# A change to a kernel

A Trainium2 kernel in Tile. Each change is traced through the code before it is run; then its result is given, and at the end why.

## The inputs

From the reference program:

~~~python
kernel_name = 'mk_decoder_preln_d2_seqx_r4_3b2358'
~~~

The reference program's inputs, by name, type and shape:

~~~text
x: float32 [16, 112, 512]
ctx_2048: float32 [16, 375, 512]
mask_BxSx4224_bf0: bool [16, 112, 1056]
L0_attn_weight_qkv: float32 [768, 512]
L0_attn_weight_proj: float32 [512, 512]
L0_xattn_ln_w: float32 [512]
L0_xattn_ln_b: float32 [512]
L0_xattn_wq: float32 [2048, 512]
L0_xattn_wq_scale: float32 []
L0_xattn_q_in_scale: float32 [512]
L0_xattn_wqx: float32 [2048, 512]
L0_xattn_wqx_scale: float32 []
L0_xattn_qx_in_scale: float32 [512]
L0_xattn_wk: float32 [1024, 512]
L0_xattn_wk_scale: float32 []
L0_xattn_k_in_scale: float32 [512]
L0_xattn_wv: float32 [1024, 512]
L0_xattn_wv_scale: float32 []
L0_xattn_v_in_scale: float32 [512]
L0_xattn_w_kv_x: float32 [2048, 512]
L0_xattn_qln_w: float32 [128]
L0_xattn_qln_b: float32 [128]
L0_xattn_kln_w: float32 [128]
L0_xattn_kln_b: float32 [128]
L0_xattn_qxln_w: float32 [128]
L0_xattn_qxln_b: float32 [128]
L0_xattn_kxln_w: float32 [128]
L0_xattn_kxln_b: float32 [128]
L0_xattn_wproj: float32 [512, 4096]
L0_xattn_proj_w_scale: float32 []
L0_xattn_proj_in_scale: float32 []
L0_xattn_proj_smooth: float32 [4096]
L0_ffn_gate_w: float32 [512, 8]
L0_ffn_w1: float32 [8, 512, 448]
L0_ffn_w2: float32 [8, 448, 512]
L0_ffn_w3: float32 [8, 512, 448]
L0_ffn_sw1: float32 [512, 448]
L0_ffn_sw2: float32 [448, 512]
L0_ffn_sw3: float32 [512, 448]
L0_ffn_expert_bias: float32 [8]
L1_attn_Wq: float32 [512, 512]
L1_attn_bq: float32 [512]
L1_attn_Wk: float32 [512, 512]
L1_attn_bk: float32 [512]
L1_attn_Wv: float32 [512, 512]
L1_attn_bv: float32 [512]
L1_attn_Wo: float32 [512, 512]
L1_attn_bo: float32 [512]
L1_xattn_wq: float32 [512, 512]
L1_xattn_wk: float32 [512, 512]
L1_xattn_wv: float32 [512, 512]
L1_xattn_wo: float32 [512, 512]
L1_ffn_W_up: float32 [2048, 512]
L1_ffn_W_gate: float32 [2048, 512]
L1_ffn_W_down: float32 [512, 2048]
~~~

## The kernel

This version passes the check below. Parts that the changes do not touch are left out, as marked.

~~~python
import math
from contextlib import ExitStack, contextmanager
import concourse.bass as bass
import concourse.tile as tile
from concourse import mybir
from concourse._compat import with_exitstack
from concourse.masks import make_identity
F32 = mybir.dt.float32
F32R = mybir.dt.float32r
BF16 = mybir.dt.bfloat16
U16 = mybir.dt.uint16
I32 = mybir.dt.int32
# ... lines 13 to 17 left out
P = 128
B, S, D = 16, 112, 512
SC = 375
CC = 125
NCH = 3
KC = D // P
# ... lines 24 to 26 left out
E, HID = 8, 448
HC = 112
MOE_WIDTHS = (KC * HID, KC * HID, 4 * D)
MT = (2 * B * S + E * (P - 1)) // P
# ... lines 31 to 33 left out
EPS = 1e-5
# ... lines 35 to 42 left out
class Ctx:
    @contextmanager
    def stage(self, name, **banks):
        pool = lambda n, **kw: self.tc.tile_pool(name=n, bufs=1, reuse_waits="tile", **kw)
        with pool(f"ps_{name}", space=PSUM) as self.psum, pool(name) as wk:
            self.banks = banks
            yield wk
def chunks(slot, at, c, n, rows=P):
    return slot[:rows, at : at + c * n].rearrange("p (c n) -> p c n", c=c)
def new_piece(k, what, dt=F32):
    return k.wpool.tile([P, PIECE], dt, tag="w", name=f"w_{what}", bufs=PIECES)
def load_piece(k, what, src):
    piece = new_piece(k, what)
    k.nc.sync.dma_start(out=piece[:, : src.shape[-1]], in_=src)
    return piece
def load_pieces(k, what, src, widths):
    pieces, at = [], 0
# ... lines 60 to 63 left out
def row_stats(k, rows, t):
    nc, n = k.nc, len(rows)
    st = k.small.tile([t, n, 6], F32, tag="bn_st", name="bn_st")
    mv = k.small.tile([t, n, 2], F32, tag="bn_mv", name="bn_mv")
    rs = k.small.tile([t, n], F32, tag="bn_rs", name="bn_rs")
# ... lines 69 to 73 left out
def normalize(k, dst, src, mv, rs, i):
    k.nc.vector.tensor_scalar(
        dst, src, mv[:, i, 0:1], rs[:, i : i + 1], ALU.subtract, ALU.mult
    )
def transposed(k, src, t):
    ps = k.psum.tile([P, KC, t], F32, tag="tr", name="ps_xt", bufs=k.banks["tr"])
    for c in range(KC):
        k.nc.tensor.transpose(ps[:, c, :], src[:, c * P : (c + 1) * P], k.ident[:t, :t])
    return ps
def block_xt(k, wk, rows, t):
    nc = k.nc
    xt = wk.tile([P, KC, len(rows) * t], F32, tag="xt", name="xt", bufs=1)
    mv, rs = row_stats(k, rows, t)
    for i, r in enumerate(rows):
        xn = wk.tile([t, D], F32, tag="xn", name="xn", bufs=2)
# ... lines 89 to 91 left out
class NarrowQuad:
    def __init__(self, k, wk, t, q, keys, v, dst, scale):
        self.k, self.wk, self.t, self.q, self.keys, self.v = k, wk, t, q, keys, v
        self.dst, self.scale = dst, scale
    def scores(self):
        k, nc, t, wk = self.k, self.k.nc, self.t, self.wk
        ps = k.psum.tile([t, 4, 512], F32, tag="quad", name="ps_s", bufs=1)
# ... lines 99 to 115 left out
        self.pr = []
        for r in range(4):
            sums = k.small.tile([t, 4], F32, tag="nq_s", name="nq_s")
            pr = wk.tile([t, 4, t], F32, tag="pr", name="pr", bufs=6)
            for j in range(4):
                nc.scalar.activation(
                    pr[:, j, :], ps[:, j, r * t : (r + 1) * t], AF.Exp, bias=mx[:, j, r : r + 1],
                    scale=self.scale, accum_out=sums[:, j : j + 1],
# ... lines 124 to 127 left out
    def transpose_probs(self, r):
        k, nc, t = self.k, self.k.nc, self.t
        ps = k.psum.tile([t, 4, t], F32, tag="tr", name="ps_pt", bufs=1)
        for j in range(4):
            nc.tensor.transpose(ps[:, j, :], self.pr[r][:, j, :], k.ident[:t, :t])
        self.pt = self.wk.tile([t, 4, t], F32, tag="ptt", name="ptt", bufs=2)
        nc.scalar.copy(self.pt, ps)
    def values(self, r):
        k, nc, t = self.k, self.k.nc, self.t
        if r == 0:
            self.av = k.psum.tile([P, 4, t], F32, tag="acc", name="ps_av", bufs=1)
        for j in range(4):
            nc.tensor.matmul(
                self.av[32 * j : 32 * j + 32, r, :], self.v(r, j), self.pt[:, j, :],
                start=True, stop=True,
            )
        if r == 3:
            nc.vector.tensor_copy(self.dst, self.av)
def narrow_attention(k, blocks):
    for step in blocks[0].before():
        step()
    todo, after = [], []
    for i, block in enumerate(blocks):
        todo += blocks[i + 1].before() if i + 1 < len(blocks) else []
        for group in range(block.groups):
            share = -(-len(todo) // (block.groups - group))
            quad = block.quad(group)
            quad.scores()
            for r in range(4):
                for _ in range(share // 4 + (r < share % 4)):
                    if todo:
                        todo.pop(0)()
                if r == 0 and after:
                    after.pop(0)()
                quad.transpose_probs(r)
                quad.values(r)
            after.append(lambda block=block, group=group: block.after(group))
    after.pop(0)()
# ... lines 166 to 176 left out
def out_rows(k, at, w, i, t, nk=KC):
    po = k.psum.tile([t, D], F32, tag="mm", name="ps_o", bufs=k.banks["mm"])
# ... lines 179 to 183 left out
class Attn0Block:
    def __init__(self, k, wk, first, groups):
        self.k, self.wk, self.first, self.groups = k, wk, first, groups
        self.rows = chunks(new_piece(k, "rows"), 0, GB, D)
        for i in range(groups):
            n = first + i
            k.nc.scalar.dma_start(
                out=self.rows[:, i, :], in_=k.a["x_sb"][n * P : (n + 1) * P, :]
            )
        self.rows = [self.rows[:, i, :] for i in range(groups)]
        self.at = {}
    def before(self):
        k, wk, nc, n = self.k, self.wk, self.k.nc, self.groups * P
        w0, w1, _ = k.weights["attn0"]
# ... lines 198 to 204 left out
        def wide(dst, w):
            ps = k.psum.tile([P, 512], F32, tag="mm", name="ps_q", bufs=2)
            for c in range(KC):
                nc.tensor.matmul(ps[:, :n], w[:, c], self.xt[:, c, :n], start=c == 0, stop=c == 3)
            nc.vector.tensor_copy(dst, ps[:, :n])
        def queries(g):
            wide(self.qt[:, g, :n], wq[:, :, g * P : (g + 1) * P])
        def values(i):
            pv = k.psum.tile([P, P], F32, tag="mm", name="ps_v", bufs=2)
            for c in range(KC):
                nc.tensor.matmul(
                    pv, self.xt[:, c, i * P : (i + 1) * P], wv[:, c, :], start=c == 0, stop=c == 3
                )
            nc.scalar.copy(self.vn[:, i, :], pv)
        return (
            [start, lambda: wide(self.kt[:, :n], wkk)]
            + [lambda g=g: queries(g) for g in range(4)]
            + [lambda i=i: values(i) for i in range(self.groups)]
            + ([lambda: first_weights(k, wk)] if self.first == GB else [])
        )
    def quad(self, i):
        self.at[i] = self.wk.tile([P, KC, P], F32, tag="at", name="at", bufs=2)
        tok = slice(i * P, (i + 1) * P)
# ... lines 228 to 231 left out
    def after(self, i):
        k, n = self.k, self.first + i
        po = out_rows(k, self.at[i], chunks(k.weights["attn0"][2], 0, KC, 512), 0, P)
        k.nc.vector.tensor_tensor(self.rows[i], self.rows[i], po, ALU.add)
        k.nc.sync.dma_start(out=k.x_dram[n * P : (n + 1) * P, :], in_=self.rows[i])
        last = n == B * S // P - 1
        for m in ([n - 1] if n else []) + ([n] if last else []):
            k.nc.sync.dma_start(
                out=k.x[m * P // B : (m + 1) * P // B],
# ... lines 241 to 247 stand in the diff
        mask = causal_mask(k, wk, P)
        m3 = mask.rearrange("p (a b) -> p a b", b=16)
        nc.gpsimd.affine_select(
            out=m3, in_=m3, pattern=[[16, 8], [0, 16]], compare_op=ALU.is_ge, fill=NEG,
            base=15, channel_multiplier=-1,
        )
        mask_to_bf(k, wk, mask)
        narrow_attention(
            k, [Attn0Block(k, wk, i, min(GB, total - i)) for i in range(0, total, GB)]
        )
def scaled_shift(k, dst, src, at):
    k.nc.scalar.activation(
        dst, src, AF.Identity, bias=k.vec[:, at + 1 : at + 2], scale=k.vec[:, at : at + 1]
    )
def rsqrt(k, dst, src, scale, bias):
    nc, n = k.nc, src.free_size()
    nc.gpsimd.tensor_scalar(dst, src, scale, bias, ALU.mult, ALU.add)
# ... lines 265 to 275 stand in the diff
    nc.vector.tensor_tensor(t, y, m, ALU.add)
    nc.gpsimd.tensor_tensor(dst, t, m, ALU.subtract)
class Weights:
    PARTS = {
        "self": (
            (0, 0, 512, 0, True), (1, 0, 256, 4, True), (1, 1024, 256, 8, False),
            (2, 0, 512, None, False),
        ),
        "cross": ((0, 0, 512, 12, True), (1, 0, 512, None, False)),
    }
    def __init__(self, k, what, q, wk):
        self.parts, self.raw = self.PARTS[what], 2 if what == "cross" and q else 3
        src = k.a[f"{what}_w"][q].rearrange("p (m n) -> p m n", n=PIECE)
        if what == "cross":
# ... lines 290 to 302 stand in the diff
        n = heads.shape[1]
        mean = k.small.tile([P, 16], F32, tag="w_mean", name="w_mean")[:, :n]
# ... lines 305 to 327 stand in the diff
def two_parts(k, out, lhs, w, first=True, last=True):
    n = w[0].shape[1]
    for c in range(n):
        for i in range(2):
            k.nc.tensor.matmul(
# ... lines 333 to 377 stand in the diff
        for i in (1, 2):
            two_parts(k, pkv[:, 2 * i - 2 : 2 * i, :], lambda c: xq[:, i, c, :], self.w.get(i))
        self.v = wk.tile([S, 2, P], F32, tag="v", name="v", bufs=4)
        sq = wk.tile([S, 6, P], F32, tag="sq", name="sq", bufs=1)
        var = k.small.tile([S, 6], F32, tag="su_v", name="su_v")
        self.qk = wk.tile([S, 6, P], F32, tag="qk", name="qk", bufs=2)
        nc.scalar.activation(sq[:, :4], pq, AF.Square)
        nc.vector.tensor_reduce(var[:, :4], sq[:, :4], AX.X, ALU.add)
        nc.scalar.activation(sq[:, 4:], pkv[:, :2, :], AF.Square)
        nc.vector.tensor_reduce(var[:, 4:], sq[:, 4:], AX.X, ALU.add)
        rsqrt(k, var, var, 1.0 / P, EPS)
        for at, n, ps in ((0, 4, pq), (4, 2, pkv[:, :2, :])):
            nc.vector.tensor_tensor(
                self.qk[:, at : at + n], ps, bc(var[:, at : at + n].unsqueeze(2), [S, n, P]),
                ALU.mult,
            )
        nc.scalar.copy(self.v, pkv[:, 2:, :])
    def transpose(self):
        k, wk, nc = self.k, self.wk, self.k.nc
# ... lines 397 to 417 stand in the diff
            nc.scalar.activation(
                self.pr[:, h, :], ps[:, h, :], AF.Exp, bias=mx[:, h : h + 1], scale=scale,
                accum_out=sums[:, h : h + 1],
            )
        nc.vector.reciprocal(sums, sums)
# ... lines 423 to 436 stand in the diff
                start=True, stop=True,
            )
        self.o = smooth_fp8(k, wk, av, 4 * self.q)
# ... lines 440 to 446 stand in the diff
    o = wk.tile([P, 4, S], F32R, tag="r8_o", name="r8_o", bufs=2)
# ... lines 448 to 454 stand in the diff
    order, then = [], 0
    for b in range(B):
        order.append((0, b))
        while then < (b - 2) * 11 // 13:
            order.append((1, then))
            then += 1
    order += [(1, b) for b in range(then, B)]
# ... lines 462 to 500 stand in the diff
    mx = k.small.tile([t, 1], F32, tag="ex_m", name="ex_m", bufs=4)
    nc.vector.tensor_reduce(mx, src, AX.X, ALU.max)
    nc.vector.tensor_scalar(mx, mx, -scale, None, ALU.mult)
    nc.scalar.activation(dst, src, AF.Exp, bias=mx, scale=scale, accum_out=sums)
class CrossUnit:
    def __init__(self, k, wk, q, b, w):
        self.k, self.wk, self.q, self.b, self.w = k, wk, q, b, w
        self.xq = wk.tile([P, KC, S], F32R, tag="xq", name="xq", bufs=2)
        k.nc.sync.dma_start(out=self.xq.bitcast(F32), in_=k.xx_dram[b])
        self.ct = wk.tile([P, KC, SC], F32, tag="ct", name="ct", bufs=2)
        k.nc.sync.dma_start(out=self.ct, in_=k.a["ctx_t"][b])
    def normed(self, dst, src):
        k, nc = self.k, self.k.nc
        t, n = src.shape[:2]
        sq = self.wk.tile([P, 4, P], F32, tag="sq", name="sq", bufs=2)[:t, :n]
        var = k.small.tile([P, n], F32, tag=f"cu_v{n}", name="cu_v")[:t]
        nc.scalar.activation(sq, src, AF.Square)
        nc.vector.tensor_reduce(var, sq, AX.X, ALU.add)
        rsqrt(k, var, var, 1.0 / P, EPS)
        nc.vector.tensor_tensor(dst, src, bc(var.unsqueeze(2), [t, n, P]), ALU.mult)
    def queries(self):
        k, wk = self.k, self.wk
        pq = k.psum.tile([S, 4, P], F32, tag="mm", name="ps_q", bufs=3)
        two_parts(k, pq, lambda c: self.xq[:, c, :], self.w.get(0))
        self.qn = wk.tile([S, 4, P], F32, tag="qn", name="qn", bufs=1)
        self.normed(self.qn, pq)
    def keys_values(self, ch):
        k, wk, nc = self.k, self.wk, self.k.nc
        w = chunks(self.w.kv, 0, KC, 512)
        if ch == 0:
            self.kn = wk.tile([CC, NCH, 2, P], F32, tag="kn", name="kn", bufs=1)
            self.vn = wk.tile([CC, NCH, 2, P], F32, tag="vn", name="vn", bufs=2)
        pkv = k.psum.tile([CC, 4, P], F32, tag="mm", name="ps_kv", bufs=3)
        for c in range(KC):
            nc.tensor.matmul(
                pkv, self.ct[:, c, ch * CC : (ch + 1) * CC], w[:, c, :], start=c == 0, stop=c == 3
            )
        self.normed(self.kn[:, ch], pkv[:, 0:2, :])
        nc.scalar.copy(self.vn[:, ch], pkv[:, 2:4, :])
    def transpose(self):
        k, wk, nc = self.k, self.wk, self.k.nc
        self.qt = wk.tile([P, 4, S], F32, tag="qt", name="qt", bufs=2)
        ps = k.psum.tile([P, 4, S], F32, tag="tr", name="ps_t", bufs=2)
        for h in range(4):
            nc.tensor.transpose(ps[:, h, :], self.qn[:, h, :], k.ident[:S, :S])
        scaled_shift(k, self.qt, ps, V_QXLN)
        self.kt = wk.tile([P, 2, SC], F32, tag="kt", name="kt", bufs=2)
        for g in range(2):
            ps = k.psum.tile([P, NCH, CC], F32, tag="tr", name="ps_t", bufs=2)
            for ch in range(NCH):
                nc.tensor.transpose(ps[:, ch, :], self.kn[:, ch, g, :], k.ident[:CC, :CC])
            scaled_shift(k, self.kt[:, g, :], ps.rearrange("p a b -> p (a b)"), V_KXLN)
    def scores(self, heads):
        k, wk, nc = self.k, self.wk, self.k.nc
        if heads[0] == 0:
            self.pr = wk.tile([S, 4, SC], F32, tag="pr", name="pr", bufs=2)
        sums = k.small.tile([S, 2], F32, tag="cx_s", name="cx_s")
        for i, h in enumerate(heads):
            ps = k.psum.tile([S, SC], F32, tag="sc", name="ps_s", bufs=2)
            nc.tensor.matmul(ps, self.qt[:, h, :], self.kt[:, h // 2, :], start=True, stop=True)
            exp_rows(k, self.pr[:, h, :], ps, 1.0 / math.sqrt(P), sums[:, i : i + 1])
        nc.vector.reciprocal(sums, sums)
        for i, h in enumerate(heads):
            pr = self.pr[:, h, :]
            nc.vector.tensor_scalar(pr, pr, sums[:, i : i + 1], None, ALU.mult)
    def transpose_probs(self):
        k, wk, nc = self.k, self.wk, self.k.nc
        self.pt = wk.tile([CC, NCH, 4, S], F32, tag="pt", name="pt", bufs=2)
        for ch in range(NCH):
            ps = k.psum.tile([CC, 4, S], F32, tag="tr", name="ps_pt", bufs=2)
            for h in range(4):
                nc.tensor.transpose(
                    ps[:, h, :], self.pr[:, h, ch * CC : (ch + 1) * CC], k.ident[:S, :S]
                )
            nc.scalar.copy(self.pt[:, ch], ps)
    def values(self):
        k, wk, nc = self.k, self.wk, self.k.nc
        av = k.psum.tile([P, 4, S], F32, tag="sc", name="ps_av", bufs=2)
        for g in range(2):
            for ch in range(NCH):
                nc.tensor.matmul(
                    av[:, 2 * g : 2 * g + 2, :], self.vn[:, ch, g, :],
                    self.pt[:, ch, 2 * g : 2 * g + 2, :], start=ch == 0, stop=ch == NCH - 1,
                )
        self.o = smooth_fp8(k, wk, av, 16 + 4 * self.q)
    def output(self):
        add_output(self.k, self.b, self.o, self.w.get(1))
def stage_fp8_cross(k):
    with k.stage("s2b", mm=3, tr=2, sc=2, acc=1) as wk:
        units = []
        for n in range(4 * B + 2):
            q, b = divmod(n, B)
            new = last = None
            if q < 4:
                if b == 0:
                    w = k.next_w
                new = CrossUnit(k, wk, q, b, w)
                units.append(new)
                new.queries()
                new.keys_values(0)
            if 0 < n <= 4 * B:
                last = units[n - 1]
                last.scores((0, 1))
            if new:
                new.keys_values(1)
            if last:
                last.scores((2, 3))
            if new:
                new.keys_values(2)
            if last:
                last.transpose_probs()
            if n > 1:
                units[n - 2].output()
            if last:
                last.values()
# ... lines 616 to 622 stand in the diff
    nc = k.nc
    gw = wk.tile([P, KC, E], F32, tag="gw", name="gw")
    nc.sync.dma_start(out=gw, in_=k.a["L0_ffn_gate_w"].rearrange("(c p) e -> p c e", p=P))
    bias = wk.tile([S, E], F32, tag="gbias", name="gbias")
    nc.sync.dma_start(out=bias, in_=k.a["gate_bias"].partition_broadcast(S))
    sh = [S, B, E]
    new = lambda n: wk.tile(sh, F32, tag=n, name=n)
    one = lambda n: wk.tile([S, B], F32, tag=n, name=n)
    io, s, bs, c = (new(f"g_{n}") for n in ("io", "s", "bs", "c"))
    m, d = one("g_m"), one("g_d")
# ... lines 633 to 636 left out
    ps = k.psum.tile(sh, F32, tag="acc", name="ps_g", bufs=1)
# ... lines 638 to 645 left out
    nc.vector.tensor_tensor(s, ps, wide(m), ALU.subtract)
# ... lines 647 to 649 left out
    nc.vector.tensor_tensor(s, s, wide(d), ALU.mult)
    nc.vector.tensor_tensor(bs, s, bc(bias.unsqueeze(1), sh), ALU.add)
    hot, gate = [], []
    for i in range(2):
        nc.vector.tensor_reduce(m, bs, AX.X, ALU.max)
        nc.vector.tensor_tensor(c, bs, wide(m), ALU.is_equal)
        nc.vector.scalar_tensor_tensor(c, c, -64.0, io, ALU.mult, ALU.add)
        nc.vector.tensor_reduce(d, c, AX.X, ALU.min)
        eq, g = new(f"g_eq{i}"), one(f"g_g{i}")
        nc.vector.tensor_tensor(eq, c, wide(d), ALU.is_equal)
        if i == 0:
            nc.vector.scalar_tensor_tensor(bs, eq, NEG, bs, ALU.mult, ALU.add)
        nc.vector.tensor_tensor(c, s, eq, ALU.mult)
        nc.vector.tensor_reduce(g, c, AX.X, ALU.add)
        hot.append(eq)
        gate.append(g)
    return hot, gate
def prefix(k, wk, x, n, tag):
    step, i = 1, 0
    while step < n:
        y = wk.tile(list(x.shape), F32, tag=f"{tag}{i % 2}", name=tag)
        k.nc.vector.tensor_copy(y[:, :step], x[:, :step])
        k.nc.vector.tensor_tensor(y[:, step:], x[:, step:], x[:, : n - step], ALU.add)
        x, step, i = y, 2 * step, i + 1
    return x
def routes(k, wk, hot, gate):
    nc = k.nc
    sh = [S, B, E]
    new = lambda n, shape, dt=F32: wk.tile(shape, dt, tag=n, name=n)
    sel = new("g_c", sh)
    nc.vector.tensor_tensor(sel, hot[0], hot[1], ALU.add)
    lower, ones = new("lower", [S, S]), new("ones", [S, S])
# ... lines 682 to 686 left out
    within = k.psum.tile(sh, F32, tag="acc", name="ps_w", bufs=1)
    nc.tensor.matmul(within, lower, sel, start=True, stop=True)
    rank = new("g_s", sh)
    nc.vector.tensor_copy(rank, within)
    per_b = k.psum.tile(sh, F32, tag="acc", name="ps_b", bufs=1)
    nc.tensor.matmul(per_b, ones, sel, start=True, stop=True)
    tot = new("g_tot", sh)
# ... lines 694 to 696 left out
    steps = new("g_st", [S, B])
# ... lines 698 to 700 left out
    over = new("g_over", [S, E, B])
# ... lines 702 to 705 left out
    nt = new("g_nt", [S, E])
    nc.vector.tensor_reduce(nt, over, AX.X, ALU.add)
    end = prefix(k, wk, nt, E, "g_end")
    first = new("g_first", [S, E])
    nc.vector.tensor_tensor(first, end, nt, ALU.subtract)
    tiles = new("g_ti", [S, MT])
    nc.gpsimd.iota(
        tiles, pattern=[[1, MT]], base=0, channel_multiplier=0, allow_small_or_imprecise_dtypes=True
    )
    past = new("g_past", [1, MT, E])
# ... lines 716 to 718 left out
    exp_f, exp_i = new("g_ef", [1, MT]), new("g_ei", [1, MT], I32)
    nc.vector.tensor_reduce(exp_f, past, AX.X, ALU.add)
    nc.vector.tensor_scalar(exp_i, exp_f, E - 1.0, None, ALU.min)
    lane = new("g_lane", [S, P])
# ... lines 723 to 725 left out
    token = new("g_tok", [S, B])
# ... lines 727 to 729 left out
    tab = k.psum.tile([P, 2, MT], F32, tag="acc", name="ps_tab", bufs=1)
    slots = []
    for i in range(2):
        r, f, t, pos = (new(f"g_{n}{i}", [S, B]) for n in "rftp")
        w = new("g_bs", sh)
# ... lines 735 to 742 left out
        slot = new(f"g_slot{i}", [S, B], I32)
        nc.vector.scalar_tensor_tensor(slot, t, float(P), pos, ALU.mult, ALU.add)
        slots.append(slot)
        what = new(f"g_what", [S, B, 2, MT])
        at = what[:, :, 0, :]
# ... lines 748 to 778 left out
def shared_expert(k, wk, xt, g):
# ... lines 780 to 783 left out
    for f in range(4):
        cols = slice(f * HC, (f + 1) * HC)
        p1 = k.psum.tile([HC, NT], F32, tag="sc", name="ps_1", bufs=2)
        p3 = k.psum.tile([HC, NT], F32, tag="mm", name="ps_3", bufs=3)
# ... lines 788 to 797 left out
        po = k.psum.tile([S, D], F32, tag="mm", name="ps_o", bufs=3)
# ... lines 799 to 810 left out
    p1 = k.psum.tile([P, HID], F32, tag="sc", name="ps_1", bufs=2)
    p3 = k.psum.tile([P, HID], F32, tag="mm", name="ps_3", bufs=3)
# ... lines 813 to 818 left out
    nc.scalar.activation(sl, p1, AF.Silu, scale=gate)
# ... lines 820 to 824 left out
    ps = k.psum.tile([HC, 4, P], F32, tag="tr", name="ps_ht", bufs=2)
# ... lines 826 to 829 left out
    po = k.psum.tile([P, D], F32, tag="mm", name="ps_y", bufs=3)
# ... lines 831 to 835 left out
def stage_moe(k):
    nc = k.nc
    with k.stage("s3", mm=3, tr=2, sc=2, acc=1) as wk:
        xt = wk.tile([P, KC, B * S], F32, tag="xts", name="xts")
        for g in range(NB):
            rows = [k.x[:, g * GB + i, :] for i in range(GB)]
            mv, rs = row_stats(k, rows, S)
            for i in range(GB):
                b = g * GB + i
                xn = wk.tile([P, D], F32, tag="row", name="xn", bufs=5)[:S]
# ... lines 846 to 849 left out
        idx, weight, slots, expert = routes(k, wk, hot, gate)
        for g in range(NB // 2):
            shared_expert(k, wk, xt, g)
        for j in range(MT):
            e = nc.sync.value_load(expert[:, j : j + 1], min_val=0, max_val=E - 1)
            src = k.a["moe_w"][bass.ds(e, 1)].rearrange("o p n -> (o p) n")
# ... lines 856 to 863 left out
        for what in ("attn1", "cross1"):
# ... lines 865 to 870 left out
class Attn1Block:
    def __init__(self, k, wk, g, rows):
        self.k, self.wk, self.g, self.groups, self.bias = k, wk, g, GB, rows
        self.at = {}
    def before(self):
        k, wk, nc = self.k, self.wk, self.k.nc
# ... lines 877 to 886 left out
            ps = k.psum.tile([P, NT], F32, tag="mm", name="ps_q", bufs=2)
# ... lines 888 to 895 left out
        def values(i):
            self.vn[i] = wk.tile([S, D], F32, tag="vn", name="vn", bufs=7)
            pv = out_rows(k, self.xt, wv, i, S)
            nc.vector.tensor_tensor(self.vn[i], pv, self.bias[:, 0, :], ALU.add)
# ... lines 900 to 906 left out
        self.at[i] = self.wk.tile([P, KC, S], F32, tag="at", name="at", bufs=2)
# ... lines 908 to 924 left out
def stage_cross1(k):
    nc = k.nc
    wq, wkk, wv, wo = (chunks(w, 0, KC, D) for w in k.weights["cross1"])
    scale = 1.0 / math.sqrt(D)
    with k.stage("s5", mm=3, tr=2, sc=2, acc=1) as wk:
        k.ternary.scales(wk)
        todo = [(q, m) for q in (0, 1) for m in range(3)]
        for g in range(NB):
# ... lines 933 to 937 left out
                    pp = k.psum.tile([P, NT], F32, tag="mm", name="ps_p", bufs=3)
# ... lines 939 to 944 left out
            for i in range(GB):
# ... lines 946 to 957 left out
                ps = k.psum.tile([S, SC + S], F32, tag="sc", name="ps_s", bufs=2)
# ... lines 959 to 966 left out
                pr = wk.tile([S, SC + S], F32, tag="pr", name="pr", bufs=2)
# ... lines 968 to 971 left out
                pt = k.psum.tile([CC, 4, S], F32, tag="tr", name="ps_pt", bufs=2)
# ... lines 973 to 980 left out
                av = k.psum.tile([P, KC, S], F32, tag="acc", name="ps_av", bufs=1)
                for f in range(KC):
                    cols = slice(f * P, (f + 1) * P)
# ... lines 984 to 990 left out
                at = wk.tile([P, KC, S], F32, tag="at", name="at", bufs=2)
# ... lines 992 to 994 left out
class Ternary:
    def __init__(self, k, pool):
        self.k, self.w = k, {}
        self.sums = pool.tile([P, 3, FQ], F32, tag="t_sums", name="t_sums")
        self.s = pool.tile([P, 3], F32, tag="t_s", name="t_s")
        self.half = pool.tile([P, 2, 3], F32, tag="t_half", name="t_half")
    def part(self, q, m):
        return self.k.a["ffn_w"][q][:, PIECE * m : PIECE * (m + 1)]
# ... lines 1003 to 1012 left out
        pt = self.k.psum.tile([P, 3], F32, tag="acc", name="ps_tot", bufs=1)
# ... lines 1014 to 1026 left out
def halves(k, hi, lo, x):
    k.nc.scalar.copy(hi, x)
    k.nc.vector.tensor_tensor(lo, x, hi.bitcast(F32), ALU.subtract)
def stage_ffn(k):
    nc, t = k.nc, k.ternary
    with k.stage("s6", mm=3, tr=2, sc=2, acc=1) as wk:
        todo = [(q, m) for q in (2, 3) for m in range(3)]
        for g in range(NB):
            rows = [k.x[:, g * GB + i, :] for i in range(GB)]
            xt = wk.tile([P, 2, KC, NT], F32R, tag="xt", name="xt", bufs=2)
            mv, rs = row_stats(k, rows, S)
            for i, r in enumerate(rows):
                xn = wk.tile([S, D], F32, tag="xn", name="xn", bufs=2)
                normalize(k, xn, r, mv, rs, i)
                ps = k.psum.tile([P, KC, S], F32, tag="sc", name="ps_xt", bufs=2)
                for c in range(KC):
                    nc.tensor.transpose(ps[:, c, :], xn[:, c * P : (c + 1) * P], k.ident[:S, :S])
                tok = slice(i * S, (i + 1) * S)
                halves(k, xt[:, 0, :, tok], xt[:, 1, :, tok], ps)
            out = [
                k.psum.tile([S, D], F32, tag="mm" if i < 3 else "acc", name="ps_o", bufs=3 if i < 3 else 1)
                for i in range(GB)
            ]
            def down(n, h):
                q, f = divmod(n, 4)
                wd = chunks(t.w[q, 2], 0, 4, D)
                for i in range(GB):
                    for part in range(2):
                        nc.tensor.matmul(
                            out[i], h[:, part, i * S : (i + 1) * S], wd[:, f, :],
                            start=n == 0 and part == 0, stop=n == 4 * FQ - 1 and part == 1,
                        )
            for n in range(4 * FQ):
                q, f = divmod(n, 4)
                if todo and f == 0:
                    for m in range(3):
                        w = wk.tile([P, 2048], F32, tag="tern", name="tern", bufs=2)
                        t.load(wk, *todo.pop(0), w)
                cols = slice(f * P, (f + 1) * P)
                pu = k.psum.tile([P, NT], F32, tag="sc", name="ps_u", bufs=2)
                pg = k.psum.tile([P, NT], F32, tag="tr", name="ps_g", bufs=2)
                for m, pp in enumerate((pu, pg)):
                    w = chunks(t.w[q, m], 0, KC, 512)
                    for c in range(KC):
                        for part in range(2):
                            nc.tensor.matmul(
                                pp, w[:, c, cols], xt[:, part, c, :],
                                start=c == 0 and part == 0, stop=c == 3 and part == 1,
                            )
                sl = wk.tile([P, NT], F32, tag="sl", name="sl", bufs=2)
                nc.scalar.activation(sl, pu, AF.Silu, scale=t.s[:, 0:1])
                hf = wk.tile([P, NT], F32, tag="hf", name="hf", bufs=2)
                nc.vector.scalar_tensor_tensor(hf, pg, t.s[:, 1:2], sl, ALU.mult, ALU.mult)
# ... lines 1080 to 1085 left out
            for i in range(GB):
                b = g * GB + i
                xo = wk.tile([S, D], F32, tag="xo", name="xo", bufs=2)
                nc.vector.scalar_tensor_tensor(
                    xo, out[i], t.s[:S, 2:3], k.x[:, b, :], ALU.mult, ALU.add
                )
                nc.sync.dma_start(out=k.out[b], in_=xo)
STAGES = (
# ... lines 1094 to 1097 left out
def program(ctx: ExitStack, tc: tile.TileContext, a, out):
    nc = tc.nc
    k = Ctx()
    k.tc, k.nc, k.a, k.out, k.weights = tc, nc, a, out, {}
    const = ctx.enter_context(tc.tile_pool(name="const", bufs=1))
    k.wpool = ctx.enter_context(tc.tile_pool(name="weights", bufs=1))
    k.small = ctx.enter_context(tc.tile_pool(name="small", bufs=3))
    dram = ctx.enter_context(tc.tile_pool(name="dram", bufs=1, space=DRAM))
    k.x_dram = dram.tile([B * S, D], F32, tag="x_dram", name="x_dram")
    k.xn_dram = dram.tile([B * S, D], F32, tag="xn_dram", name="xn_dram")
    k.y_dram = dram.tile([MT * P, D], F32, tag="y_dram", name="y_dram")
    k.xq_dram = dram.tile([B, P, 3, KC, S], F32, tag="xq_dram", name="xq_dram")
    k.yx_dram = dram.tile([B, P, KC, S], BF16, tag="yx_dram", name="yx_dram")
# ... lines 1111 to 1123 left out
    k.c_proj = const.tile([P, 1], F32, tag="c_proj", name="c_proj")
    nc.vector.tensor_tensor(
        k.c_proj, k.scal[:, S_PIN : S_PIN + 1], k.scal[:, S_PW : S_PW + 1], ALU.mult
    )
    k.ternary = Ternary(k, const)
    k.x = const.tile([P, B, D], F32, tag="x", name="x")[:S]
    k.minus_half = const.tile([P, 1], F32, tag="mhalf", name="mhalf")
    nc.gpsimd.memset(k.minus_half, -0.5)
    k.q_gain, k.q_bias, k.w_cols = (
        const.tile([P, 16], F32, tag=n, name=n) for n in ("q_gain", "q_bias", "w_cols")
    )
    four = lambda v: v.rearrange("p (v c) -> p v c", v=4)
    for dst, at in ((k.q_gain, V_LNW), (k.q_bias, V_LNB)):
        row = bc(k.vec[:, at : at + KC].unsqueeze(1), [P, 4, KC])
        nc.vector.tensor_tensor(four(dst), four(k.r_ins), row, ALU.mult)
    nc.vector.tensor_tensor(
        four(k.w_cols), four(k.vec[:, V_INS : V_INS + 16]),
        bc(k.scal[:, S_WQ : S_WQ + 4].unsqueeze(2), [P, 4, KC]), ALU.mult,
    )
    k.weights["attn0"] = load_pieces(k, "attn0", a["attn0_w"], (2048, 1024, 2048))
    for stage in STAGES:
        stage(k)
def laid_out(i):
    import numpy as np
    c = np.ascontiguousarray
    def kxm(w):
        n, kk = w.shape
        return w.T.reshape(kk // P, P, n).transpose(1, 0, 2)
    def pack(*parts):
        return np.concatenate([w.reshape(P, -1) for w in parts], axis=1)
    qkv = i["L0_attn_weight_qkv"].reshape(4, 192, D)
    q0, k0, v0 = (qkv[:, lo:hi].reshape(-1, D) for lo, hi in ((0, 128), (128, 160), (160, 192)))
    q0 = q0.reshape(4, 4, 32, D).transpose(1, 0, 2, 3).reshape(D, D)
    o0 = i["L0_attn_weight_proj"].reshape(D, 4, 4, 32).transpose(0, 2, 1, 3).reshape(D, D)
# ... lines 1158 to 1167 left out
    def cross_w(q):
        kv = np.concatenate([four(wkv[:1024], q), four(wkv[1024:], q)])
        at = 2048 + 512 * q
        return pack(kxm(four(i["L0_xattn_wqx"], q)), kxm(kv), kxm(wproj[:, at : at + 512]))
    def ffn_w(q):
        return pack(kxm(four(up, q)), kxm(four(gate, q)), kxm(down[:, 512 * q : 512 * (q + 1)]))
    cols = [i["L0_xattn_ln_w"], i["L0_xattn_ln_b"]]
    cols += [i[f"L0_xattn_{n}_in_scale"] for n in ("q", "k", "v", "qx")]
    cols += [i[f"L0_xattn_{n}ln_{x}"] for n in ("q", "k", "qx", "kx") for x in "wb"]
    cols += [i["L0_xattn_proj_smooth"], i["L1_attn_bq"], i["L1_attn_bk"]]
    scalars = ("wq_scale", "wk_scale", "wv_scale", "wqx_scale", "proj_in_scale", "proj_w_scale")
    got = {
        "x_sb": i["x"].transpose(1, 0, 2).reshape(B * S, D),
# ... lines 1181 to 1186 left out
        "vecs": np.concatenate([v.reshape(-1, P).T for v in cols], axis=1),
# ... lines 1188 to 1191 left out
    for what, names in (("attn1", "attn_W"), ("cross1", "xattn_w")):
        got[f"{what}_w"] = np.stack([kxm(i[f"L1_{names}{n}"]).reshape(P, -1) for n in "qkvo"])
    def expert_w(w1, w3, w2):
        w2 = np.pad(w2.reshape(4, HC, D).transpose(1, 0, 2), ((0, P - HC), (0, 0), (0, 0)))
# ... lines 1196 to 1201 left out
def kernel(**inputs):
# ... lines 1203 to 1205 left out
    arrays = laid_out({n: np.asarray(v) for n, v in inputs.items()})
# ... lines 1207 to 1211 left out
    out = nc.dram_tensor("out", (B, S, D), F32, kind="ExternalOutput").ap()
# ... lines 1213 to 1216 left out
~~~

## The check

Each version is built for the chip and then run in the instruction-level simulator with its race detector on. The run must end, and the outputs must be finite and agree with the reference within bounds. A version can fail by a data race, a semaphore race, a deadlock, NaN or inf, wrong values, a read of memory that it has not written, or a refusal by the build. The simulator fills memory that was never written with NaN and refuses most reads of bytes that still belong to an earlier tile. Tile gives a tile its slot at its first write; tiles of one tag take their slots in the order in which the code first writes them, while other ready work may be reordered; a deadlock over slots is found when the kernel is built.

## Change 1, to the kernel above

~~~diff
--- before.py
+++ after.py
@@ -241,7 +241,7 @@
                 in_=k.x_dram[m * P : (m + 1) * P, :].rearrange("(s b) d -> s b d", b=B),
             )
 def first_weights(k, wk):
-    k.next_w = [Weights(k, "self", 0, wk)]
+    k.next_w = [Weights(k, "self", 0, wk).step(12)]
 def stage_attn0(k):
     nc, total = k.nc, B * S // P
     with k.stage("s1", mm=2, tr=1, acc=1, quad=4) as wk:
@@ -265,11 +265,11 @@
     nc.gpsimd.tensor_tensor(
         dst, dst, bc(k.minus_half[: dst.shape[0]], [dst.shape[0], n]), ALU.pow
     )
-def round_fp8(k, wk, y, dst):
+def round_fp8(k, wk, y, dst, tag="r8"):
     nc = k.nc
     n = y.shape[1]
-    m = wk.tile([P, n, S], BF16, tag="r8_m", name="r8_m", bufs=2)
-    t = wk.tile([P, n, S], BF16, tag="r8_t", name="r8_t", bufs=2)
+    m = wk.tile([P, n, S], BF16, tag=f"{tag}_m", name="r8_m", bufs=2)
+    t = wk.tile([P, n, S], BF16, tag=f"{tag}_t", name="r8_t", bufs=2)
     nc.vector.tensor_scalar(y, y, FP8_MAX, -FP8_MAX, ALU.min, ALU.max)
     nc.vector.tensor_scalar(m.bitcast(U16), y.bitcast(U16), 0x7F80, None, ALU.bitwise_and)
     nc.vector.tensor_scalar(m, m, 2.0**-6, 1.5 * 2.0**4, ALU.max, ALU.mult)
@@ -290,13 +290,21 @@
             self.kv = load_piece(k, "kv", src[:, 1])
             for c in range(4):
                 self.center(k, self.kv[:, 512 * c : 512 * c + 256])
-        self.hi, self.lo = [], []
+        self.hi, self.lo, self.todo = {}, {}, []
         for n, m in enumerate((0, 2) if what == "cross" else range(3)):
-            self.hi.append(new_piece(k, what, F32R))
-            self.lo.append(new_piece(k, what, F32R))
             for part in self.parts:
                 if part[0] == n:
-                    self.part(k, wk, src[:, m], *part)
+                    for first in range(0, 4 * part[2], 512):
+                        self.todo.append(
+                            (n, lambda m=m, part=part, first=first: self.part(
+                                k, wk, what, src[:, m], first, *part
+                            ))
+                        )
+    def step(self, count, pieces=3):
+        while count and self.todo and self.todo[0][0] < pieces:
+            self.todo.pop(0)[1]()
+            count -= 1
+        return self
     @staticmethod
     def center(k, w):
         nc, heads = k.nc, w.rearrange("p (h d) -> p h d", d=P)
@@ -305,23 +313,22 @@
         nc.vector.tensor_reduce(mean, heads, AX.X, ALU.add)
         nc.vector.tensor_scalar(mean, mean, 1.0 / P, None, ALU.mult)
         nc.vector.tensor_tensor(heads, heads, bc(mean.unsqueeze(2), [P, n, P]), ALU.subtract)
-    def part(self, k, wk, src, n, at, width, scale, centered):
+    def part(self, k, wk, what, src, first, n, at, width, scale, centered):
         nc = k.nc
-        for first in range(0, 4 * width, 512):
-            raw = wk.tile([P, 512], F32, tag="raw", name="raw", bufs=self.raw)
-            cols = slice(at + first, at + first + 512)
-            nc.sync.dma_start(out=raw, in_=src[:, cols])
-            for i in range(0, 512, width):
-                c = (first + i) // width
-                col = k.c_proj if scale is None else k.w_cols[:, scale + c : scale + c + 1]
-                nc.scalar.activation(
-                    raw[:, i : i + width], raw[:, i : i + width], AF.Copy, scale=col
-                )
-            if centered:
-                self.center(k, raw)
-            hi, lo = self.hi[n][:, cols], self.lo[n][:, cols]
-            nc.scalar.copy(hi, raw)
-            nc.gpsimd.tensor_tensor(lo, raw, hi.bitcast(F32), ALU.subtract)
+        if n not in self.hi:
+            self.hi[n], self.lo[n] = new_piece(k, what, F32R), new_piece(k, what, F32R)
+        raw = wk.tile([P, 512], F32, tag="raw", name="raw", bufs=self.raw)
+        cols = slice(at + first, at + first + 512)
+        nc.sync.dma_start(out=raw, in_=src[:, cols])
+        for i in range(0, 512, width):
+            c = (first + i) // width
+            col = k.c_proj if scale is None else k.w_cols[:, scale + c : scale + c + 1]
+            nc.scalar.activation(raw[:, i : i + width], raw[:, i : i + width], AF.Copy, scale=col)
+        if centered:
+            self.center(k, raw)
+        hi, lo = self.hi[n][:, cols], self.lo[n][:, cols]
+        nc.scalar.copy(hi, raw)
+        nc.gpsimd.tensor_tensor(lo, raw, hi.bitcast(F32), ALU.subtract)
     def get(self, part):
         n, at, width = self.parts[part][:3]
         return [chunks(w, at, 4, width) for w in (self.hi[n], self.lo[n])]
@@ -333,45 +340,58 @@
                 out, lhs(c), w[i][:, c, :], start=first and c == 0 and i == 0,
                 stop=last and c == n - 1 and i == 1,
             )
-def quantize(k, wk, b):
-    nc = k.nc
-    x = k.x[:, b, :]
-    st = k.small.tile([S, 6], F32, tag="qz_st", name="qz_st")
-    mv = k.small.tile([S, 2], F32, tag="qz_mv", name="qz_mv")
-    rs = k.small.tile([S, 1], F32, tag="qz_rs", name="qz_rs")
-    nc.vector.bn_stats(st, x)
-    nc.vector.bn_aggr(mv, st)
-    rsqrt(k, rs, mv[:, 1:2], 1.0 + EPS, EPS * EPS)
-    xn = wk.tile([S, D], F32, tag="xn", name="xn", bufs=2)
-    nc.vector.tensor_scalar(xn, x, mv[:, 0:1], rs, ALU.subtract, ALU.mult)
-    ps = transposed(k, xn, S)
-    xq = wk.tile([P, 3, KC, S], F32R, tag="xq", name="xq", bufs=3)
-    for first, n in ((0, 2), (2, 1), (3, 1)):
-        y = wk.tile([P, n * KC, S], BF16, tag="r8_y", name="r8_y", bufs=3)
-        for i in range(n * KC):
-            at = KC * first + i
-            nc.scalar.activation(
-                y[:, i, :], ps[:, i % KC, :], AF.Identity, bias=k.q_bias[:, at : at + 1],
-                scale=k.q_gain[:, at : at + 1],
-            )
-        if first < 3:
+class Quantized:
+    def __init__(self, k, wk, b):
+        self.k, self.wk, self.b = k, wk, b
+    def normalize(self):
+        k, nc = self.k, self.k.nc
+        x = k.x[:, self.b, :]
+        st = k.small.tile([S, 6], F32, tag="qz_st", name="qz_st")
+        mv = k.small.tile([S, 2], F32, tag="qz_mv", name="qz_mv")
+        rs = k.small.tile([S, 1], F32, tag="qz_rs", name="qz_rs")
+        nc.vector.bn_stats(st, x)
+        nc.vector.bn_aggr(mv, st)
+        rsqrt(k, rs, mv[:, 1:2], 1.0 + EPS, EPS * EPS)
+        self.xn = self.wk.tile([S, D], F32, tag="xn", name="xn", bufs=1)
+        nc.vector.tensor_scalar(self.xn, x, mv[:, 0:1], rs, ALU.subtract, ALU.mult)
+    def scaled(self):
+        k, wk, nc = self.k, self.wk, self.k.nc
+        ps = transposed(k, self.xn, S)
+        self.y = []
+        for first, n in ((0, 2), (2, 1), (3, 1)):
+            y = wk.tile([P, n * KC, S], BF16, tag=f"y_{first}", name="y", bufs=1)
+            for i in range(n * KC):
+                at = KC * first + i
+                nc.scalar.activation(
+                    y[:, i, :], ps[:, i % KC, :], AF.Identity, bias=k.q_bias[:, at : at + 1],
+                    scale=k.q_gain[:, at : at + 1],
+                )
+            self.y.append(y)
+        nc.sync.dma_start(out=k.yx_dram[self.b], in_=y)
+    def rounded(self):
+        k, wk = self.k, self.wk
+        xq = wk.tile([P, 3, KC, S], F32R, tag="xq", name="xq", bufs=2)
+        for first, n in ((0, 2), (2, 1)):
             to = xq[:, first : first + n].rearrange("p v c s -> p (v c) s")
-            round_fp8(k, wk, y, to)
-        else:
-            nc.sync.dma_start(out=k.yx_dram[b], in_=y)
-    nc.sync.dma_start(out=k.xq_dram[b], in_=xq.bitcast(F32))
+            round_fp8(k, wk, self.y[first // 2], to, "q8")
+        k.nc.sync.dma_start(out=k.xq_dram[self.b], in_=xq.bitcast(F32))
+        return xq
+def quantized(k, wk, b):
+    xq = wk.tile([P, 3, KC, S], F32R, tag="xq_again", name="xq", bufs=2)
+    k.nc.sync.dma_start(out=xq.bitcast(F32), in_=k.xq_dram[b])
     return xq
 def quantize_cross(k, wk, b):
-    y = wk.tile([P, KC, S], BF16, tag="r8_y", name="r8_y", bufs=3)
+    y = wk.tile([P, KC, S], BF16, tag="r8_y", name="r8_y", bufs=2)
     k.nc.sync.dma_start(out=y, in_=k.yx_dram[b])
-    xq = wk.tile([P, KC, S], F32, tag="xqx", name="xqx", bufs=2)
+    xq = wk.tile([P, KC, S], F32, tag="xqx", name="xqx", bufs=1)
     round_fp8(k, wk, y, xq)
     k.nc.sync.dma_start(out=k.xx_dram[b], in_=xq)
 class SelfUnit:
-    def __init__(self, k, wk, q, b, w, xq):
-        self.k, self.wk, self.q, self.b, self.w, self.xq = k, wk, q, b, w, xq
-    def project(self):
-        k, wk, nc, xq = self.k, self.wk, self.k.nc, self.xq
+    def __init__(self, k, wk, q, b):
+        self.k, self.wk, self.q, self.b = k, wk, q, b
+    def project(self, w, xq):
+        k, wk, nc = self.k, self.wk, self.k.nc
+        self.w = w
         pq = k.psum.tile([S, 4, P], F32, tag="mm", name="ps_q", bufs=3)
         two_parts(k, pq, lambda c: xq[:, 0, c, :], self.w.get(0))
         pkv = k.psum.tile([S, 4, P], F32, tag="mm", name="ps_kv", bufs=3)
@@ -397,21 +417,21 @@
         self.qt = wk.tile([P, 4, S], F32, tag="qt", name="qt", bufs=2)
         self.kt = wk.tile([P, 2, S], F32, tag="kt", name="kt", bufs=2)
         for dst, h0, n, at in ((self.qt, 0, 4, V_QLN), (self.kt, 4, 2, V_KLN)):
-            ps = k.psum.tile([P, n, S], F32, tag="tr", name="ps_t", bufs=2)
+            ps = k.psum.tile([P, n, S], F32, tag="sc", name="ps_t", bufs=k.banks["sc"])
             for h in range(n):
                 nc.tensor.transpose(ps[:, h, :], self.qk[:, h0 + h, :], k.ident[:S, :S])
             scaled_shift(k, dst, ps, at)
     def scores(self):
         k, wk, nc = self.k, self.wk, self.k.nc
         scale = 1.0 / math.sqrt(P)
-        ps = k.psum.tile([S, 4, S], F32, tag="sc", name="ps_s", bufs=2)
+        ps = k.psum.tile([S, 4, S], F32, tag="sc", name="ps_s", bufs=k.banks["sc"])
         for h in range(4):
             nc.tensor.matmul(
                 ps[:, h, :], self.qt[:, h, :], self.kt[:, h // 2, :], start=True, stop=True
             )
         mx = k.small.tile([S, 4], F32, tag="su_m", name="su_m")
         sums = k.small.tile([S, 4], F32, tag="su_s", name="su_s")
-        self.pr = wk.tile([S, 4, S], F32, tag="pr", name="pr", bufs=3)
+        self.pr = wk.tile([S, 4, S], F32, tag="pr", name="pr", bufs=2)
         nc.vector.tensor_reduce(mx, ps, AX.X, ALU.max)
         nc.vector.tensor_scalar(mx, mx, -scale, None, ALU.mult)
         for h in range(4):
@@ -423,14 +443,14 @@
         nc.gpsimd.tensor_tensor(self.pr, self.pr, bc(sums.unsqueeze(2), [S, 4, S]), ALU.mult)
     def transpose_probs(self):
         k, wk, nc = self.k, self.wk, self.k.nc
-        ps = k.psum.tile([S, 4, S], F32, tag="tr", name="ps_pt", bufs=2)
+        ps = k.psum.tile([S, 4, S], F32, tag="sc", name="ps_pt", bufs=k.banks["sc"])
         for h in range(4):
             nc.tensor.transpose(ps[:, h, :], self.pr[:, h, :], k.ident[:S, :S])
         self.pt = wk.tile([S, 4, S], F32, tag="pt", name="pt", bufs=2)
         nc.scalar.copy(self.pt, ps)
     def values(self):
         k, wk, nc = self.k, self.wk, self.k.nc
-        av = k.psum.tile([P, 4, S], F32, tag="sc", name="ps_av", bufs=2)
+        av = k.psum.tile([P, 4, S], F32, tag="sc", name="ps_av", bufs=k.banks["sc"])
         for g in range(2):
             nc.tensor.matmul(
                 av[:, 2 * g : 2 * g + 2, :], self.v[:, g, :], self.pt[:, 2 * g : 2 * g + 2, :],
@@ -440,7 +460,7 @@
     def output(self):
         add_output(self.k, self.b, self.o, self.w.get(3))
 def smooth_fp8(k, wk, av, h0):
-    y = wk.tile([P, 4, S], BF16, tag="r8_y", name="r8_y", bufs=3)
+    y = wk.tile([P, 4, S], BF16, tag="r8_y", name="r8_y", bufs=2)
     k.nc.vector.tensor_tensor(
         y, av, bc(k.r_smooth[:, h0 : h0 + 4].unsqueeze(2), [P, 4, S]), ALU.mult
     )
@@ -448,7 +468,8 @@
     round_fp8(k, wk, y, o)
     return o
 def add_output(k, b, o, w):
-    acc = k.psum.tile([S, D], F32, tag="acc", name="ps_acc", bufs=1)
+    tag = "acc" if "acc" in k.banks else "sc"
+    acc = k.psum.tile([S, D], F32, tag=tag, name="ps_acc", bufs=k.banks[tag])
     two_parts(k, acc, lambda h: o[:, h, :], w)
     k.nc.vector.tensor_tensor(k.x[:, b, :], k.x[:, b, :], acc, ALU.add)
 def self_order():
@@ -462,39 +483,43 @@
     return order + [(q, b) for q in (2, 3) for b in range(B)]
 def stage_fp8_self(k):
     nc = k.nc
-    with k.stage("s2a", mm=3, tr=2, sc=2, acc=1) as wk:
-        units, weights, order = [], k.next_w, self_order()
+    with k.stage("s2a", mm=3, tr=1, sc=4) as wk:
+        order = self_order()
         total = len(order)
-        for n in range(total + 3):
-            at = lambda i: units[n - i] if 0 <= n - i < total else None
-            if n < total:
-                q, b = order[n]
-                if q == 0:
-                    xq = quantize(k, wk, b)
-                else:
-                    xq = wk.tile([P, 3, KC, S], F32R, tag="xq", name="xq", bufs=3)
-                    nc.sync.dma_start(out=xq.bitcast(F32), in_=k.xq_dram[b])
-                units.append(SelfUnit(k, wk, q, b, weights[q], xq))
-                units[n].project()
-            if at(1):
-                at(1).scores()
-            if at(2):
-                at(2).transpose_probs()
-            if at(3):
-                at(3).output()
-                if n == 4:
-                    weights.append(Weights(k, "self", 1, wk))
-                q, b = order[n - 3]
-                if b == B - 1 and q < 3:
-                    weights.append(
-                        Weights(k, "self", q + 2, wk) if q < 2 else Weights(k, "cross", 0, wk)
-                    )
-                if q == 2:
-                    quantize_cross(k, wk, b)
-            if at(2):
-                at(2).values()
-            if at(0):
-                at(0).transpose()
+        units = [SelfUnit(k, wk, q, b) for q, b in order]
+        inputs = {n: Quantized(k, wk, b) for n, (q, b) in enumerate(order) if q == 0}
+        weights = k.next_w + [Weights(k, "self", q, wk) for q in (1, 2, 3)]
+        weights.append(Weights(k, "cross", 0, wk))
+        last = [order.index((q, B - 1)) for q in range(4)]
+        def at(n):
+            return units[n] if 0 <= n < total else None
+        with k.tc.manual_schedule(engines={mybir.EngineType.PE}):
+            for n in range(-2, total + 4):
+                if n + 2 in inputs:
+                    inputs[n + 2].normalize()
+                if n + 1 in inputs:
+                    inputs[n + 1].scaled()
+                if n >= -1 and n + 1 < total:
+                    new = inputs[n + 1].rounded() if n + 1 in inputs else quantized(k, wk, order[n + 1][1])
+                if at(n):
+                    units[n].project(weights[order[n][0]], xq)
+                xq = new if n >= -1 else None
+                if at(n - 1):
+                    units[n - 1].transpose()
+                if at(n - 2):
+                    units[n - 2].scores()
+                if at(n - 3):
+                    units[n - 3].transpose_probs()
+                if at(n - 4):
+                    units[n - 4].output()
+                if at(n - 3):
+                    units[n - 3].values()
+                weights[1].step(3)
+                for q in range(3):
+                    if n >= last[q]:
+                        weights[q + 2].step(3, 3 if n >= last[q] + 4 else 2)
+                if at(n - 4) and order[n - 4][0] == 2:
+                    quantize_cross(k, wk, order[n - 4][1])
         k.next_w = weights[-1]
 def exp_rows(k, dst, src, scale, sums):
     nc, t = k.nc, dst.shape[0]
@@ -616,7 +641,7 @@
             if new:
                 new.transpose()
             if b == 2 and q < 3:
-                k.next_w = Weights(k, "cross", q + 1, wk)
+                k.next_w = Weights(k, "cross", q + 1, wk).step(8)
             if b == 2 and q == 3:
                 k.weights["shared"] = load_pieces(k, "shared", k.a["shared_w"], MOE_WIDTHS)
 def gates(k, wk, xts):
~~~

### Trace

1. Hunks in order.
- `first_weights`: self weights 0 are built with `.step(12)`.
- `round_fp8`: gains a `tag` for its m/t tiles.
- `Weights.__init__`/`step`/`part`: hi/lo become dicts, and pieces of tag "w" are first written lazily, chunk by chunk. The kv piece of "cross" stays in the constructor.
- `quantize` becomes `Quantized` (xn, y_0, y_2, y_3, xq, q8_m, q8_t) and `quantized` (xq_again). `quantize_cross` and `smooth_fp8` get smaller `bufs`.
- `SelfUnit`: PSUM tiles move from "tr" to "sc", and pr goes from 3 bufs to 2.
- `add_output`: uses "acc" or "sc".
- `stage_fp8_self`: a new pipeline with PE in manual order, banks mm=3, tr=1, sc=4, and all `Weights` constructed at the start.
- `stage_fp8_cross`: `.step(8)`.

2. Chunk counts. Self parts give 4·512/512 = 4, then 2, 2 and 4, which is 12 chunks; cross gives 4 + 4 = 8. `.step(12)` and `.step(8)` with `pieces=3` therefore finish everything, since every n is below 3. The lambda binds m, part and first as defaults, and the call supplies (k, wk, what, src[:, m], first, n, at, width, scale, centered) as the new signature expects. `get` indexes `self.hi[n]` with the same n. `step` returns self, so `k.next_w` has the right type in both places.

3. Are the weights written before they are read? In `self_order`, (1,0) follows b=4 (22//13 = 1), so it is index 5. (0,15) is index 15 + 10 = 25, and last[1] = 31. `weights[1].step(3)` runs at n = -2, -1, 0, 1 and finishes before n=5. weights[2] gets 3, 3, 2 chunks at n=25..27, then 3 and 1 at n=29 and 30, ahead of (2,0) at 32. weights[3] is done at 36, ahead of 48. weights[4] gets its 8 chunks soon after last[2] = 47. In code order each write precedes its reads.

4. PSUM. Banks are 3 + 1 + 4 = 8, and every tile fits 2 KiB (448 fp32, or 512 for `ps_acc`). Per trip the "sc" first writes run transpose twice, scores, probs, acc, values, and each is consumed by ScalarE or VectorE work that needs nothing later on PE. No cycle arises there.

5. Does `xn` with `bufs=1` close a cycle? `inputs[n + 2].normalize()` stands before `inputs[n + 1].scaled()`, which still reads the older xn. The write of the new xn waits for those PE transposes, and the transposes need only the older xn. Only PE is in manual order, so VectorE work can be reordered around the wait. No cycle closes.

6. Other slots.
- v with 4: `project(n)` writes while v(n-3) awaits `values`, four live.
- qk, qt, pr with 2: producer and consumer are one trip apart.
- r8_o with 2: `output(n-4)` stands before `values(n-3)`.
- xq and xq_again with 2: `xq` and `new` are one trip apart; `xq = new` at n is what `project` uses at n+1, so indices agree.
- y tiles with 1: written in `scaled` and read in `rounded` in the same trip.

All close.

7. SBUF of s2a, bytes per partition: xn 2048, y 3584, xq 10752, xq_again 10752, q8_m/t 7168, r8_m/t 3584, r8_y 1792, xqx 1792, r8_o 3584, v 4096, sq 3072, qk 6144, qt 3584, kt 1792, pr 3584, pt 3584, raw 6144. The sum is 77056.
The old s2b of the passing code: xq 3584, ct 12000, sq 4096, qn 2048, kn 3072, vn 6144, qt 3584, kt 6000, pr 12000, pt 10752, r8_y 2688, r8_m/t 3584, r8_o 3584, raw 4096, which is 77232. That passed, so the new s2a fits beside the same constants.

8. Piece slots: the value of `PIECES` is left out. It can be bounded. The Trainium skill's SBUF page puts usable space at about 208 KiB per partition, 212992 bytes. A piece is 2048·4 = 8192 bytes, since `chunks(t.w[q, m], 0, KC, 512)` and the 2048-wide attn0 piece match `PIECE`. `k.x` takes 16·512·4 = 32768. The passing s2b leaves 212992 − 32768 − 77232 = 102992 before constants, so at most 12 pieces fit (98304); 13 would need 106496. The FFN stage also keeps `t.w[q, m]` for 4 × 3 = 12 parts across all groups, which suggests 12 from the other side, although the lines that allocate them are left out. The old self stage needed 6 + 6 = 12.

9. Is the new demand within 12? Before the loop, `weights.append(Weights(k, "cross", 0, wk))` runs the constructor, which still executes `self.kv = load_piece(k, "kv", src[:, 1])`. That DMA is a first write in tag "w", ahead in code of every self-1 piece. Its last readers are in s2b, `w = chunks(self.w.kv, 0, KC, 512)`, so the slot stays held throughout s2a. Formerly cross weights appeared only when q=2 had ended.
Held slots: self 0 six, kv one, total 7. At n=-2, self 1 writes hi and lo of n=0, total 9. At n=-1, hi and lo of its n=1, total 11. At n=0 its ninth chunk reaches n=2: hi makes 12, and lo needs a thirteenth.

10. Can that thirteenth slot come free? The attn0 and rows pieces end with s1 and are not in the count. Self 0's n=0 and n=1 pieces are last read by `project` of unit 25, and n=2 by the `output` of unit 25 at trip 29. kv is freed in s2b. Unit 5 is (1,0); its `output` at n=9 calls `self.w.get(3)`, part `(2, 0, 512, None, False)`, and so reads self 1's lo of n=2. With `manual_schedule(engines={mybir.EngineType.PE})`, PE takes that matmul at trip 9, before `project` of unit 25 at trip 25. So the lo write waits for a release by PE at trip 25, and PE at trip 9 waits for the lo write. Reordering other engines does not help, because both ends sit in PE's fixed order.

11. Do the step gates prevent this? `3 if n >= last[q] + 4 else 2` holds back only weights[q+2]; `weights[1].step(3)` has no gate, and deferring it would still leave unit 5 needing the piece. The later handovers have the same count: self 2's six beside kv and self 1's six. The gate balances only if kv is not counted or a thirteenth slot exists.

12. Remaining accesses. `normalize` for (0,b) reads k.x row b before any output to that row. xq_dram[b] is written before `quantized` reads it, and yx_dram[b] before `quantize_cross`. Tile tracks these accesses, so none is left unordered. The bf16 inputs and operand kinds of the rounding are unchanged.

13. Weighing: the only fault found is the slot cycle of steps 9 and 10, certain on every schedule if the pool has 12 pieces, which the space sum points to. A hidden larger capacity or piece count would let it through. The forecast is that the build finds a deadlock over the "w" slots: the early kv piece takes the slot that self 1's last lo piece needs.

Verdict before the run: it deadlocks (chance of passing: 24 in 100).

### Result

The version deadlocked.

~~~text
DeadlockException: Deadlock detected!
Tile w_self_2418 (needed by I-2423, InstTensorTensor from kernel.py::331) is waiting for a slot of tag 'w' of pool 'weights' (bufs=12); all of that tag's slots are held by w_kv_2177, w_self_2206, w_self_2207, w_self_2294, w_self_2295, w_self_2417, w_self_748, w_self_749, w_self_786, w_self_787, w_self_820, w_self_821.
Tile raw_2535 (needed by I-2536, InstDMACopy from kernel.py::322) is waiting for a slot of tag 'raw' (without tag= or offset=, a tile's tag is its name) of pool 's2a' (bufs=3); all of that tag's slots are held by raw_2419, raw_2525, raw_2530.
Tile xn_3776 (needed by I-3777, InstTensorScalarPtr from kernel.py::356) is waiting for a slot of tag 'xn' (without tag= or offset=, a tile's tag is its name) of pool 's2a' (bufs=1); all of that tag's slots are held by xn_3530.
Tile qz_mv_4409 (needed by I-4412, InstBNStatsAggregate from kernel.py::353) is waiting for a slot of tag 'qz_mv' (without tag= or offset=, a tile's tag is its name) of pool 'small' (bufs=3); all of that tag's slots are held by qz_mv_3770, qz_mv_3878, qz_mv_4163.
Tile qz_st_5146 (needed by I-5149, InstBNStats from kernel.py::352) is waiting for a slot of tag 'qz_st' (without tag= or offset=, a tile's tag is its name) of pool 'small' (bufs=3); all of that tag's slots are held by qz_st_4408, qz_st_4654, qz_st_4900.
Tile xq_4171 (needed by I-4172, InstDMACopy from kernel.py::381) is waiting for a slot of tag 'xq_again' of pool 's2a' (bufs=2); all of that tag's slots are held by xq_3532, xq_3778.
If the tiles on a line above must be live at the same time, raise bufs= for their tag or give some of them another tag.
  line 1238, in kernel: with tile.TileContext(nc) as tc:
~~~

## Trying a fix

Steps 9 and 10 found this fault. The message confirms `bufs=12`: `w_kv_2177` holds one slot, self 0 holds `w_self_748` to `w_self_821`, self 1 holds five, and `w_self_2418` is its last `lo`. Repair: load kv as the last cross step behind the existing gate, and count it in s2b.

~~~diff
--- before.py
+++ after.py
@@ -287,8 +287,4 @@
         self.parts, self.raw = self.PARTS[what], 2 if what == "cross" and q else 3
         src = k.a[f"{what}_w"][q].rearrange("p (m n) -> p m n", n=PIECE)
-        if what == "cross":
-            self.kv = load_piece(k, "kv", src[:, 1])
-            for c in range(4):
-                self.center(k, self.kv[:, 512 * c : 512 * c + 256])
         self.hi, self.lo, self.todo = {}, {}, []
         for n, m in enumerate((0, 2) if what == "cross" else range(3)):
@@ -301,4 +297,10 @@
                             ))
                         )
+        if what == "cross":
+            self.todo.append((2, lambda: self.load_kv(k, src[:, 1])))
+    def load_kv(self, k, src):
+        self.kv = load_piece(k, "kv", src)
+        for c in range(4):
+            self.center(k, self.kv[:, 512 * c : 512 * c + 256])
     def step(self, count, pieces=3):
         while count and self.todo and self.todo[0][0] < pieces:
@@ -642,5 +644,5 @@
                 new.transpose()
             if b == 2 and q < 3:
-                k.next_w = Weights(k, "cross", q + 1, wk).step(8)
+                k.next_w = Weights(k, "cross", q + 1, wk).step(9)
             if b == 2 and q == 3:
                 k.weights["shared"] = load_pieces(k, "shared", k.a["shared_w"], MOE_WIDTHS)
~~~

Self 0 and self 1 now fill exactly 12 slots. Each later handover reuses four slots after the last `project` and two after the last `output`. The kv piece is first written at n=51, after the output of unit 47 has freed self 2's last pair, and before s2b reads it. In s2b, two cross sets need 10 slots, and `step(9)` completes each. The remaining risk is a different slot cycle or race hidden behind this deadlock; the counts show none. Chance of passing: 83 in 100.

The patched version passed the check.

The run confirms that with kv behind the gate the build finds slots and the check passes; the patched version was not run on a chip. The patch cures the fault and keeps the early constructors. It gives up an early kv load: in s2b kv is now the last of nine steps. "two after the last `output`" holds for the self handovers; cross 0 takes one there. Building cross 0 inside the loop would be another place.

## Why change 1 failed

A tile holds its slot from its first write until its last access. All the pieces that hold slots here are last read by PE, so the wait can end only if some holder's last access comes, in the order of PE, before PE first needs the waiting tile. Before the change, the cross weights were built only after the output of (2, 15), so self 0 and self 1 alone filled the tag.

On a chip. The build stops while the instructions are being ordered, so no program exists and nothing reaches a chip.

On a chip. The build stops while the instructions are being ordered, so no program exists and nothing reaches a chip.

The trace in hindsight. Steps 9 and 10 decided the case and hold. Step 8 inferred 12 pieces although `PIECES` is left out, and the message bore it out. The parenthesis of step 4 is wrong: `ps_q` and `ps_kv` also hold 512 fp32, which still fits 2 KiB. Step 6 is inexact on the y tiles: `y_3` is read by the DMA to `k.yx_dram` in `scaled`, not in `rounded`, which does not change its conclusion. Step 11 counts 13 at the handover to self 2, but self 1's n=0 and n=1 pieces are released after trip 31's `project`, before unit 32 needs self 2, so that case would likely only wait (not run). The patched version loads kv at trip 51 and does not have it at that handover. The `xn` line of the message does not contradict step 5: that wait is likely secondary, as the patched version passes with `xn` still at `bufs=1`.

To carry over. When a change moves object construction ahead of a loop, check which constructors still write a pool tile at once, and count that tag's live slots against `bufs` at each first write. Where the count exceeds `bufs`, ask whether some holder can be released without work that itself needs the waiting tile; a fixed engine order, as of PE here, adds to what that release depends on.
